# A change to a kernel

A Trainium2 kernel in Tile for eight cores. Each change is traced through the code before it is run; then its result is given, and at the end why.

## The inputs

From the reference program:

~~~python
kernel_name = 'mk_adaln_d1_jaxref_r4_543b01'
~~~

The reference program's inputs, by name, type and shape, before any split over the cores:

~~~text
L0_attn_x: bfloat16 [8, 512, 256]
L0_attn_norm_w: bfloat16 [256]
L0_attn_W_in: bfloat16 [256, 1024]
L0_attn_conv_w: bfloat16 [512, 1, 4]
L0_attn_conv_b: bfloat16 [512]
L0_attn_W_x: bfloat16 [512, 96]
L0_attn_W_dt: bfloat16 [64, 512]
L0_attn_b_dt: bfloat16 [512]
L0_attn_A_log: bfloat16 [512, 16]
L0_attn_D_skip: bfloat16 [512]
L0_attn_W_out: bfloat16 [512, 256]
L0_ffn_Wg: bfloat16 [256, 8]
L0_ffn_gamma: bfloat16 [8, 256]
L0_ffn_beta: bfloat16 [8, 256]
L0_ffn_W1: bfloat16 [8, 256, 1024]
L0_ffn_b1: bfloat16 [8, 1024]
L0_ffn_W2: bfloat16 [8, 1024, 256]
L0_ffn_b2: bfloat16 [8, 256]
L0_c: bfloat16 [8, 256]
L0_wmod: bfloat16 [256, 1536]
~~~

## The kernel

This version passes the check below.

~~~python
from contextlib import ExitStack
import concourse.bass as bass
import concourse.tile as tile
from concourse import mybir
F32 = mybir.dt.float32
BF = mybir.dt.bfloat16
F16 = mybir.dt.float16
ALU = mybir.AluOpType
AF = mybir.ActivationFunctionType
PSUM = bass.MemoryType.PSUM
L, D, DIN, S, R, KC = 512, 256, 512, 16, 64, 4
NE, F = 8, 1024
NF = F // 128
NT = L // 128
ND = DIN // 128
NC = 8
RX = R + 2 * S
CORES = ("core_a", "core_b", "hbm")
def input_shard_spec():
    return {
        "L0_attn_x": (CORES, None, None),
        "L0_c": (CORES, None),
        "L0_ffn_W1": (CORES, None, None),
        "L0_ffn_gamma": (CORES, None),
        "L0_ffn_beta": (CORES, None),
        "L0_ffn_b1": (CORES, None),
    }
def kernel(tc, ins, outs):
    with ExitStack() as es:
        _body(tc, ins, outs[0], es)
def _body(tc, ins, out, es):
    nc = tc.nc
    V, A, G, PE, SP = nc.vector, nc.scalar, nc.gpsimd, nc.tensor, nc.sync
    es.enter_context(nc.allow_non_contiguous_dma(reason="small vectors"))
    W = es.enter_context(tc.tile_pool(name="w", bufs=1))
    K = es.enter_context(tc.tile_pool(name="k", bufs=2))
    K1 = es.enter_context(tc.tile_pool(name="k1", bufs=1))
    K3 = es.enter_context(tc.tile_pool(name="k3", bufs=3))
    DR = es.enter_context(tc.tile_pool(name="dr", bufs=2, space=bass.MemoryType.DRAM))
    PD = es.enter_context(tc.tile_pool(name="pd", bufs=2, space=PSUM))
    PB = es.enter_context(tc.tile_pool(name="pb", bufs=1, space=PSUM))
    PZ = es.enter_context(tc.tile_pool(name="pz", bufs=2, space=PSUM))
    PS = es.enter_context(tc.tile_pool(name="ps", bufs=2, space=PSUM))
    def pd(shape=(128, 4, 128), dt=F32):
        return PD.tile(list(shape), dt, name="pd", tag="pd")
    def ps(shape=(128, 4, 128), dt=F32):
        return PS.tile(list(shape), dt, name="ps", tag="ps")
    def pz(shape=(128, 4, 128), dt=F32):
        return PZ.tile(list(shape), dt, name="pz", tag="pz")
    w1g = W.tile([128, NE, 2 * F], BF, name="w1g")
    every = [W.tile([128, NC, D], BF, name="every%d" % t) for t in range(NT)]
    def after(ins, *prev):
        for q in prev:
            tc.add_manual_dep(ins.ins, q.ins.name, mybir.DependencyInfo(mybir.DependencyClass.NoSync, mybir.DependencyReason.DATA),
                              reason="table order")
        return ins
    state = {"set": None, "users": []}
    def use_set(name):
        p = after(A.preload_act_table_set(name), *state["users"])
        state["set"], state["users"] = p, []
    def in_set(ins):
        state["users"].append(after(ins, state["set"]))
    cc = es.enter_context(tc.collective(replica_groups=[list(range(NC))], shared_outs=[w1g[:]] + [e[:] for e in every], sems=1 + NT))
    use_set("silu_and_others")
    def load(shape, src, name, eng=SP, dt=BF, pool=W, tag=None):
        t = pool.tile(shape, dt, name=name, tag=tag or name)
        eng.dma_start(t[:], src)
        return t
    x_sb = W.tile([128, NT, D], BF, name="x_sb")
    xsrc = ins["L0_attn_x"][0].rearrange("(t p) d -> p t d", p=128)
    c_sb = load([128, 2], ins["L0_c"][0].rearrange("(k p) -> p k", p=128), "c_sb")
    wmod = W.tile([128, 2, 1536], BF, name="wmod")
    wms = ins["L0_wmod"].rearrange("(k p) m -> p k m", p=128)
    SP.dma_start(wmod[:, :, 0:512], wms[:, :, 0:512])
    SP.dma_start(x_sb[:, 0, :], xsrc[:, 0, :])
    w_in = load([128, 2, 2 * DIN], ins["L0_attn_W_in"].rearrange("(k p) m -> p k m", p=128), "w_in")
    nw = load([128, 2], ins["L0_attn_norm_w"].rearrange("(k p) -> p k", p=128), "nw", A)
    cw_in = load([128, ND, KC], ins["L0_attn_conv_w"].rearrange("(k p) o t -> p k (o t)", p=128), "cw_in", A)
    cbr = load([ND, 128], ins["L0_attn_conv_b"].rearrange("(k p) -> k p", p=128), "cbr")
    w_x = load([128, ND, RX], ins["L0_attn_W_x"].rearrange("(k p) m -> p k m", p=128), "w_x")
    w_dt = load([R, DIN], ins["L0_attn_W_dt"][:, :], "w_dt")
    bdr = load([ND, 128], ins["L0_attn_b_dt"].rearrange("(k p) -> k p", p=128), "bdr")
    al = load([128, ND, S], ins["L0_attn_A_log"].rearrange("(k p) s -> p k s", p=128), "al")
    SP.dma_start(x_sb[:, 1:, :], xsrc[:, 1:, :])
    w1 = load([128, 2, F], ins["L0_ffn_W1"][0].rearrange("(k p) f -> p k f", p=128), "w1")
    gam = load([128, 2], ins["L0_ffn_gamma"][0].rearrange("(k p) -> p k", p=128), "gam")
    bet = load([128, 2], ins["L0_ffn_beta"][0].rearrange("(k p) -> p k", p=128), "bet")
    b1 = load([1, F], ins["L0_ffn_b1"][:, :], "b1")
    dsk = load([128, ND], ins["L0_attn_D_skip"].rearrange("(k p) -> p k", p=128), "dsk")
    SP.dma_start(wmod[:, :, 512:], wms[:, :, 512:])
    w_out = load([128, ND, D], ins["L0_attn_W_out"].rearrange("(k p) m -> p k m", p=128), "w_out")
    wg = load([128, 2, NE], ins["L0_ffn_Wg"].rearrange("(k p) e -> p k e", p=128), "wg")
    b2 = load([NE, D], ins["L0_ffn_b2"][:, :], "b2")
    w2 = []
    def load_w2(tag):
        e = len(w2)
        w2.append(load([128, NF, D], ins["L0_ffn_W2"][e].rearrange("(k p) d -> p k d", p=128), "w2_%d" % e, tag=tag))
    for e in range(4):
        load_w2("w2_%d" % e)
    ones = W.tile([128, 128], F32, name="ones")
    V.memset(ones[:], 1.0)
    mhalf = W.tile([128, 3], F32, name="mhalf")
    V.memset(mhalf[:], -0.5)
    eps5 = W.tile([128, 1], F32, name="eps5")
    V.memset(eps5[:], 1e-5)
    eps6 = W.tile([128, 1], F32, name="eps6")
    V.memset(eps6[:], 1e-6)
    ind = W.tile([ND, ND, 128], BF, name="ind")
    G.affine_select(out=ind[:], in_=ones[0:ND, :].unsqueeze(1).to_broadcast([ND, ND, 128]), compare_op=ALU.is_equal, fill=0.0, base=0,
                    pattern=[[-1, ND], [0, 128]], channel_multiplier=1)
    inv = W.tile([1, 128], BF, name="inv")
    V.memset(inv[:], 1.0 / D)
    ident_f = W.tile([128, 128], F32, name="ident_f")
    G.affine_select(out=ident_f[:], in_=ones[:], compare_op=ALU.is_equal, fill=0.0, base=0, pattern=[[-1, 128]], channel_multiplier=1)
    ident = W.tile([128, 128], BF, name="ident")
    V.tensor_copy(ident[:], ident_f[:])
    xi = W.tile([128, ND, L + KC - 1], BF, name="xi")
    G.memset(xi[:, :, 0:KC - 1], 0.0)
    def diag(dst, col, n):
        G.affine_select(out=dst, in_=col.unsqueeze(2).to_broadcast([128, n, 128]), compare_op=ALU.is_equal, fill=0.0, base=0,
                        pattern=[[0, n], [-1, 128]], channel_multiplier=1)
    th_c = W.tile([128, 2], F32, name="th_c")
    in_set(A.activation(th_c[:], c_sb[:], AF.Tanh, scale=0.5))
    sc = W.tile([128, 2], F32, name="sc")
    V.scalar_tensor_tensor(sc[:], th_c[:], 1.0, c_sb[:], ALU.add, ALU.mult)
    scf = K1.tile([128, 2, 128], F32, name="scf", tag="ot")
    scr = W.tile([128, 4, 128], BF, name="scr")
    for k in range(2):
        V.tensor_scalar(scf[:, k, :], ones[:], sc[:, k:k + 1], 0.5, ALU.mult, ALU.mult)
    V.tensor_copy(scr[:, 0:2, :], scf[:])
    V.tensor_sub(scr[:, 2:4, :], scf[:], scr[:, 0:2, :])
    mod = W.tile([128, 4, D], F32, name="mod")
    def modrows(j):
        p = PB.tile([128, 512], F32, name="pacc" if j == 2 else "py")
        for k in range(4):
            PE.matmul(p[:], scr[:, k, :], wmod[:, k % 2, j * 512:(j + 1) * 512], start=(k == 0), stop=(k == 3))
        return p
    p = modrows(0)
    sa = W.tile([128, D], F32, name="sa")
    ca1 = W.tile([128, D], F32, name="ca1")
    V.tensor_scalar_add(ca1[:], p[:, D:], 1.0)
    A.copy(sa[:], p[:, 0:D])
    win = W.tile([128, 2, 2 * DIN], BF, name="win")
    nw32 = W.tile([128, 2], F32, name="nw32")
    V.tensor_copy(nw32[:], nw[:])
    for k in range(2):
        A.activation(win[:, k, :], w_in[:, k, :], AF.Copy, scale=nw32[:, k:k + 1])
    cdiag = W.tile([128, ND * KC, 128], BF, name="cdiag")
    diag(cdiag[:], cw_in[:].rearrange("p a b -> p (a b)"), ND * KC)
    Aneg = W.tile([128, ND, S], F32, name="Aneg")
    xnT = W.tile([128, 2, L], BF, name="xnT")
    hga = W.tile([128, NT, D], F32, name="hga")
    szg = W.tile([128, NT, ND, 128], BF, name="szg")
    xc = W.tile([128, NT, ND, 128], BF, name="xc")
    xd = W.tile([RX, L], BF, name="xd")
    dts, uTs = {}, {}
    tsl = lambda t: slice(t * 128, (t + 1) * 128)
    def pre_ln(t0, t1):
        n = t1 - t0
        mv = K.tile([128, 3, 2], F32, name="mv1")
        for t in range(t0, t1):
            st = K.tile([128, 6], F32, name="st1")
            V.bn_stats(st[:], x_sb[:, t, :])
            V.bn_aggr(mv[:, t - t0, :], st[:])
        rs = K.tile([128, 3], F32, name="rs1")
        V.tensor_scalar_add(rs[:, 0:n], mv[:, 0:n, 1], 1e-5)
        G.tensor_tensor(rs[:, 0:n], rs[:, 0:n], mhalf[:, 0:n], ALU.pow)
        yield
        ss = K.tile([128, 3], F32, name="ss1")
        for t in range(t0, t1):
            j = t - t0
            xh = K1.tile([128, D], F32, name="xh1")
            V.tensor_scalar(xh[:], x_sb[:, t, :], mv[:, j, 0:1], rs[:, j:j + 1], ALU.subtract, ALU.mult)
            V.tensor_mul(xh[:], xh[:], ca1[:])
            V.tensor_add(hga[:, t, :], xh[:], sa[:])
            sq = K1.tile([128, D], BF, name="sq1")
            A.activation(sq[:], hga[:, t, :], AF.Square, accum_out=ss[:, j:j + 1])
            yield
        V.tensor_scalar(ss[:, 0:n], ss[:, 0:n], 1.0 / D, 1e-5, ALU.mult, ALU.add)
        G.tensor_tensor(ss[:, 0:n], ss[:, 0:n], mhalf[:, 0:n], ALU.pow)
        for t in range(t0, t1):
            xn = K1.tile([128, D], BF, name="xn1")
            V.tensor_scalar_mul(xn[:], hga[:, t, :], ss[:, t - t0:t - t0 + 1])
            p = (pz if t else ps)([128, 2, 128], BF)
            for k in range(2):
                PE.transpose(p[:, k, :], xn[:, k * 128:(k + 1) * 128], ident[:])
            V.tensor_copy(xnT[:, :, tsl(t)], p[:])
            yield
    def proj_x(t, pool):
        p = pool()
        for k in range(ND):
            for j in range(2):
                PE.matmul(p[:, k, :], win[:, j, tsl(k)], xnT[:, j, tsl(t)], start=(j == 0), stop=(j == 1))
        return p
    def put_x(t, p):
        A.copy(xi[:, :, KC - 1 + t * 128:KC - 1 + (t + 1) * 128], p[:])
    def proj_z(t, pool):
        p = pool()
        for k in range(ND):
            for j in range(2):
                PE.matmul(p[:, k, :], win[:, j, DIN + k * 128:DIN + (k + 1) * 128], xnT[:, j, tsl(t)], start=(j == 0), stop=(j == 1))
        return p
    def conv(t, pool):
        p = pool()
        PE.matmul(p[:], cbr[:], ind[:], start=True, stop=False)
        for k in range(ND):
            for j in range(KC):
                PE.matmul(p[:, k, :], cdiag[:, k * KC + j, :], xi[:, k, t * 128 + j:t * 128 + j + 128], start=False, stop=(k == ND - 1 and j == KC - 1))
        return p
    def silu(dst, p):
        in_set(A.activation(dst, p[:], AF.Silu))
    def pre_dt(t):
        p = ps([RX, 128])
        for k in range(ND):
            PE.matmul(p[:], w_x[:, k, :], xc[:, t, k, :], start=(k == 0), stop=(k == ND - 1))
        yield
        V.tensor_copy(xd[:, tsl(t)], p[:])
        p = ps()
        PE.matmul(p[:], bdr[:], ind[:], start=True, stop=False)
        yield
        for k in range(ND):
            PE.matmul(p[:, k, :], w_dt[:, tsl(k)], xd[0:R, tsl(t)], start=False, stop=(k == ND - 1))
        p2 = ps([128, S])
        PE.matmul(p2[:], xd[:, tsl(t)], ident[0:RX, R:R + S], start=True, stop=True)
        crep = creps[t] = K.tile([128, S, 128], BF, name="crep")
        cd = DR.tile([S, 128], BF, name="cd")
        SP.dma_start(cd[:], xd[R + S:R + 2 * S, tsl(t)])
        SP.dma_start(crep[:], cd[:].unsqueeze(0).to_broadcast([128, S, 128]))
        yield
        bt = K1.tile([128, S], BF, name="bt")
        V.tensor_copy(bt[:], p2[:])
        xm = K1.tile([128, ND, 128], F32, name="xm")
        V.tensor_scalar_min(xm[:], p[:], 40.0)
        yield
        A.activation(xm[:], xm[:], AF.Exp)
        in_set(A.activation(xm[:], xm[:], AF.Ln, bias=ones[:, 0:1]))
        bd = bds[t] = K.tile([128, S, 128], BF, name="bd")
        diag(bd[:], bt[:], S)
        yield
        dt = dts[t] = K.tile([128, ND, 128], F32, name="dt")
        V.tensor_max(dt[:], p[:], xm[:])
        u = K1.tile([128, ND, 128], BF, name="u")
        V.tensor_mul(u[:], dt[:], xc[:, t])
        yield
        p = ps([128, ND, 128], BF)
        for k in range(ND):
            PE.transpose(p[:, k, :], u[:, k, :], ident[:])
        yield
        uTs[t] = K.tile([128, DIN], BF, name="uT")
        V.tensor_copy(uTs[t][:], p[:].rearrange("p k d -> p (k d)"))
        yield
    bds, creps = {}, {}
    hls, dAs, crs, pys, pds, hss, hcs = {}, {}, {}, {}, {}, {}, {}
    def exps(g):
        i, q = divmod(g, 4)
        t, k = divmod(i, ND)
        if q == 0:
            dAs[i] = K3.tile([128, S, 128], F16, name="dA")
        dA = dAs[i]
        for s in range(q * 4, q * 4 + 4):
            A.activation(dA[:, s, :], dts[t][:, k, :], AF.Exp, scale=Aneg[:, k, s:s + 1])
    def first(g):
        i, q = divmod(g, 4)
        t, k = divmod(i, ND)
        dA = dAs[i]
        if t == 0:
            V.memset(dA[:, q * 4:q * 4 + 4, 0:1], 0.0)
        elif q == 3:
            crs[i] = K.tile([128, S], BF, name="cr")
            V.tensor_mul(crs[i][:], dA[:, :, 0], hls[t - 1, k][:])
            V.memset(dA[:, :, 0:1], 0.0)
    def dbu(g):
        i, q = divmod(g, 4)
        t, k = divmod(i, ND)
        qs = slice(q * 4, q * 4 + 4)
        p = pds[g] = pd()
        PE.matmul(p[:], uTs[t][:, tsl(k)], bds[t][:, qs, :], start=True, stop=(t == 0))
        if t > 0:
            PE.matmul(p[:, :, 0], ident[:], crs[i][:, qs], start=False, stop=True)
    def scan(g):
        i, q = divmod(g, 4)
        t, k = divmod(i, ND)
        if q % 2 == 0:
            hss[g // 2] = K3.tile([128, 8, 128], BF, name="hs")
        hs = hss[g // 2]
        a = (q % 2) * 4
        V.tensor_tensor_scan(hs[:, a:a + 4, :].rearrange("p a b -> p (a b)"), dAs[i][:, q * 4:q * 4 + 4, :].rearrange("p a b -> p (a b)"),
                             pds[g][:].rearrange("p a b -> p (a b)"), 0.0, ALU.mult, ALU.add)
    def hmulc(m):
        i, q = divmod(m, 2)
        t, k = divmod(i, ND)
        hs = hss[m]
        if t < NT - 1:
            if q == 0:
                hls[t, k] = K.tile([128, S], BF, name="hl%d" % k)
            G.tensor_copy(hls[t, k][:, q * 8:q * 8 + 8], hs[:, :, 127])
        hc = hcs[m] = K3.tile([128, 8, 128], BF, name="hc")
        (V if m >= NG // 2 - 2 else G).tensor_mul(hc[:], hs[:], creps[t][:, q * 8:q * 8 + 8, :])
    def ysum(m):
        i, q = divmod(m, 2)
        t, k = divmod(i, ND)
        if k == 0 and q == 0:
            pys[t] = PB.tile([128, ND, 128], F32, name="py")
        py = pys[t]
        if q == 0:
            PE.matmul(py[:, k, :], ddiag[:, k, :], xc[:, t, k, :], start=True, stop=False)
        for s in range(8):
            PE.matmul(py[:, k, :], ident[:], hcs[m][:, s, :], start=False, stop=(q == 1 and s == 7))
    x1s, h2s, xes, cwTs, r2s = {}, {}, {}, {}, {}
    def rstd(var, eps, name):
        r = K.tile([128, 1], F32, name=name)
        in_set(A.activation(r[:], var, AF.Ln, bias=eps[:]))
        A.activation(r[:], r[:], AF.Exp, scale=-0.5)
        return r
    def post(t):
        yg = K1.tile([128, ND, 128], BF, name="yg")
        V.tensor_mul(yg[:], pys[t][:], szg[:, t])
        yield
        po = ps([128, D])
        for k in range(ND):
            PE.matmul(po[:], yg[:, k, :], w_out[:, k, :], start=(k == 0), stop=(k == ND - 1))
        yield
        x1 = K.tile([128, D], F32, name="x1")
        V.tensor_add(x1[:], po[:], hga[:, t, :])
        st = K1.tile([128, 6], F32, name="st2")
        mv = K.tile([128, 2], F32, name="mv2")
        V.bn_stats(st[:], x1[:])
        V.bn_aggr(mv[:], st[:])
        yield
        rs = rstd(mv[:, 1:2], eps5, "rs2")
        yield
        h2 = K1.tile([128, D], F32, name="h2")
        V.tensor_scalar(h2[:], x1[:], mv[:, 0:1], rs[:], ALU.subtract, ALU.mult)
        E2 = V
        E2.tensor_mul(h2[:], h2[:], cb1)
        E2.tensor_add(h2[:], h2[:], sb)
        yield
        p = ps([128, 2, 128])
        for k in range(2):
            PE.transpose(p[:, k, :], h2[:, tsl(k)], ident_f[:])
        st = K.tile([128, 6], F32, name="st3")
        mv = K.tile([128, 2], F32, name="mv3")
        V.bn_stats(st[:], h2[:])
        V.bn_aggr(mv[:], st[:])
        yield
        h2T = K1.tile([128, 2, 128], F32, name="h2T")
        V.tensor_copy(h2T[:], p[:])
        rs3 = rstd(mv[:, 1:2], eps6, "rs3")
        yield
        p = ps([128, NE])
        for k in range(2):
            PE.matmul(p[:], h2T[:, k, :], wg32[:, k, :], start=(k == 0), stop=(k == 1))
        xh3 = K1.tile([128, D], F32, name="xh3")
        V.tensor_scalar(xh3[:], h2[:], mv[:, 0:1], rs3[:], ALU.subtract, ALU.mult)
        xp = K1.tile([128, D], BF, name="xp")
        V.tensor_scalar_add(xp[:], xh3[:], 1.0)
        yield
        scs = K1.tile([128, NE], F32, name="scs")
        V.tensor_copy(scs[:], p[:])
        m8 = K.tile([128, 8], F32, name="m8")
        V.max(m8[:], scs[:])
        nm = K.tile([128, 1], F32, name="nm")
        V.tensor_scalar_mul(nm[:], m8[:, 0:1], -1.0)
        yield
        ex = K.tile([128, NE], F32, name="ex")
        A.activation(ex[:], scs[:], AF.Exp, bias=nm[:])
        yield
        sm = K.tile([128, 1], F32, name="sm")
        V.scalar_tensor_tensor(ex[:], scs[:], m8[:, 1:2], ex[:], ALU.is_ge, ALU.mult, accum_out=sm[:])
        V.reciprocal(sm[:], sm[:])
        cw = K.tile([128, NE], BF, name="cw")
        V.tensor_scalar_mul(cw[:], ex[:], sm[:])
        yield
        dg = K1.tile([128, NE, 128], BF, name="dg")
        diag(dg[:], cw[:], NE)
        p = ps([NE, 128])
        PE.matmul(p[:], cw[:], ident[:], start=True, stop=True)
        yield
        cwT = K.tile([NE, 128], BF, name="cwT")
        V.tensor_copy(cwT[:], p[:])
        xe = K.tile([128, 2, NE, 128], BF, name="xe")
        xes[t], cwTs[t], r2s[t] = xe, cwT, x1
        for q in range(2):
            pp = [ps(), ps()]
            for k in range(2):
                PE.matmul(pp[k][:], xp[:, tsl(k)], dg[:, q * 4:q * 4 + 4, :], start=True, stop=True)
            yield
            V.tensor_copy(xe[:, 0, q * 4:q * 4 + 4, :], pp[0][:])
            A.copy(xe[:, 1, q * 4:q * 4 + 4, :], pp[1][:])
            if q == 0:
                if t == 0:
                    cc.wait_inc(cc.sems[0], 16, acquire=[w1g[:]])
                moe_q.append(moe(t))
            yield
        G.tensor_mul(h2[:], h2[:], gb)
        G.tensor_add(x1[:], h2[:], x1[:])
        yield
    paccs, moe_q = {}, []
    def moe(t):
        pacc, xe = PB.tile([128, D], F32, name="pacc"), xes[t]
        def second(m, hb):
            e, q = divmod(m, 2)
            for j in range(4):
                ft = q * 4 + j
                PE.matmul(pacc[:], hb[:, j, :], w2[e][:, ft, :], start=False, stop=(e == NE - 1 and ft == NF - 1))
        def relu(m):
            hb = hbs[m] = K3.tile([128, 4, 128], BF, name="hb")
            A.activation(hb[:], pm.pop(m)[:], AF.Relu)
        pm, hbs, n = {}, {}, 2 * NE
        for m in range(n + 2):
            if m < n:
                e, q = divmod(m, 2)
                p = pm[m] = pz()
                for j in range(4):
                    ft = q * 4 + j
                    for k in range(2):
                        PE.matmul(p[:, j, :], w1g[:, e, k * F + ft * 128:k * F + (ft + 1) * 128], xe[:, k, e, :], start=(k == 0), stop=(k == 1))
            if 0 < m <= n:
                relu(m - 1)
            if m == 2:
                PE.matmul(pacc[:], cwTs[t][:], b2[:], start=True, stop=False)
            if m > 1:
                second(m - 2, hbs[m - 2])
            yield
        paccs[t] = pacc
        fin(t)
        yield
    def fin(t):
        ot = K1.tile([128, D], F32, name="ot")
        FE = V if t == NT - 1 else G
        V.tensor_mul(ot[:], paccs[t][:], gb)
        ob = K.tile([128, D], BF, name="ob")
        FE.tensor_add(ob[:], ot[:], r2s[t][:])
        cc.remote_dma_broadcast_einops(every[t][:], ob[:], remote_sem=cc.sems[1 + t], repeat="R p f -> S p R f")
    def put(t):
        cc.wait_inc(cc.sems[1 + t], 16, acquire=[every[t][:]])
        SP.dma_start(out[:, tsl(t), :].rearrange("r p d -> p r d"), every[t][:])
    sb, cb1, ga, gb = mod[:, 1, :], mod[:, 2, :], mod[:, 0, :], mod[:, 3, :]
    wg32 = W.tile([128, 2, NE], F32, name="wg32")
    def fold_m():
        gam32 = W.tile([128, 2], F32, name="gam32")
        V.tensor_copy(gam32[:], gam[:])
        bmg = W.tile([128, 2], F32, name="bmg")
        V.tensor_sub(bmg[:], bet[:], gam32[:])
        V.tensor_scalar_mul(bmg[:], bmg[:], 1.0 / D)
        mfold = W.tile([128, 2, 2, 128], BF, name="mfold")
        for kp in range(2):
            for k in range(2):
                if k == kp:
                    V.tensor_scalar(mfold[:, kp, k, :], ident_f[:], gam32[:, k:k + 1], bmg[:, k:k + 1], ALU.mult, ALU.add)
                else:
                    V.tensor_scalar_mul(mfold[:, kp, k, :], ones[:], bmg[:, kp:kp + 1])
        yield
        folds.append(mfold)
    folds = []
    def fold_w1():
        mfold = folds[0]
        w1m = K1.tile([128, 2, F], BF, name="w1m", tag="win_raw")
        for k in range(2):
            for hf in range(2):
                p = pz([128, 512])
                sl = slice(hf * 512, hf * 512 + 512)
                for kp in range(2):
                    PE.matmul(p[:], mfold[:, kp, k, :], w1[:, kp, sl], start=(kp == 0), stop=False)
                PE.matmul(p[:], inv[:], b1[:, sl], start=False, stop=True)
                yield
                if hf:
                    A.copy(w1m[:, k, sl], p[:])
                else:
                    V.tensor_copy(w1m[:, k, sl], p[:])
                yield
        cc.remote_dma_broadcast_einops(w1g[:], w1m[:].rearrange("p k f -> p (k f)"), remote_sem=cc.sems[0], repeat="R p f -> S p R f")
        load_w2("w1")
        yield
    def mod_rest():
        for j in (1, 2):
            p = modrows(j)
            A.copy(mod[:, 2 * j - 2:2 * j, :], p[:].rearrange("p (a d) -> p a d", a=2))
            yield
        V.tensor_scalar_add(cb1, cb1, 1.0)
    def clampgate(g):
        sg = K1.tile([128, D], F32, name="cgs", tag="xh3")
        V.tensor_scalar(sg[:], g, 0.0, 2.0, ALU.is_ge, ALU.mult)
        ab = K1.tile([128, D], F32, name="cga", tag="ot")
        V.scalar_tensor_tensor(ab[:], g, -1.0, g, ALU.mult, ALU.max)
        V.tensor_scalar_max(ab[:], ab[:], 0.25)
        V.scalar_tensor_tensor(g, sg[:], -1.0, ab[:], ALU.add, ALU.mult)
    def gates():
        for tag in ("wmod", "cdiag", "win"):
            load_w2(tag)
        clampgate(ga)
        yield
        clampgate(gb)
        yield
        for k in range(ND):
            V.tensor_mul(w_out[:, k, :], w_out[:, k, :], ga)
            yield
        V.tensor_copy(wg32[:], wg[:])
    def hga_rest(t):
        G.tensor_mul(hga[:, t, :], hga[:, t, :], ga)
        yield
        G.tensor_add(hga[:, t, :], hga[:, t, :], x_sb[:, t, :])
        yield
    def run(*gens):
        for g in gens:
            for _ in g:
                pass
    def chain(*gens):
        for g in gens:
            yield from g
    warm = W.tile([128, 512], BF, name="warm")
    V.memset(warm[:], 0.0)
    wp = pd()
    with tc.high_priority(offset=-3000):
        for _ in range(24):
            PE.matmul(wp[:], warm[:, 0:128], warm[:], start=True, stop=True)
    with tc.high_priority(offset=-250):
        run(mod_rest(), fold_m())
    dskb = W.tile([128, ND], BF, name="dskb")
    V.tensor_copy(dskb[:], dsk[:])
    ddiag = W.tile([128, ND, 128], BF, name="ddiag")
    diag(ddiag[:], dskb[:], ND)
    LA, NG = 6, 64
    run(pre_ln(0, 1))
    p = proj_x(0, ps)
    put_x(0, p)
    pc = conv(0, ps)
    silu(xc[:, 0], pc)
    pzz = proj_z(0, ps)
    silu(szg[:, 0], pzz)
    run(pre_ln(1, NT))
    for t in range(1, NT):
        put_x(t, proj_x(t, pz))
    use_set("natural_log_exp_and_others")
    in_set(A.activation(Aneg[:], al[:], AF.Exp))
    V.tensor_scalar_mul(Aneg[:], Aneg[:], -1.0)
    with tc.high_priority(offset=300):
        run(pre_dt(0))
    dbu(0)
    for g in range(LA):
        exps(g)
    pcs, pzs = {}, {}
    for t, pool in ((1, pz), (2, ps), (3, None)):
        pcs[t] = conv(t, pool or (lambda: PB.tile([128, ND, 128], F32, name="pacc")))
        pzs[t] = proj_z(t, pool or (lambda: PB.tile([128, ND, 128], F32, name="py")))
    E = mybir.EngineType
    es.enter_context(tc.manual_schedule(engines={E.PE, E.Activation, E.DVE, E.Pool}))
    use_set("silu_and_others")
    for t in range(1, NT):
        silu(xc[:, t], pcs[t])
    for t in range(1, NT):
        silu(szg[:, t], pzs[t])
    use_set("natural_log_exp_and_others")
    sides = [(1, gates()), (5, pre_dt(1)), (8, fold_w1()), (0, hga_rest(0)), (17, pre_dt(2)), (24, hga_rest(1)), (33, pre_dt(3)), (40, hga_rest(2)), (44, hga_rest(3))]
    post_q = iter(())
    credit = 0.0
    def step_side(g):
        while sides and sides[0][0] <= g:
            try:
                next(sides[0][1])
                return
            except StopIteration:
                sides.pop(0)
    def step_moe():
        while moe_q:
            try:
                next(moe_q[0])
                return
            except StopIteration:
                moe_q.pop(0)
    ne, nf = LA, 0
    def more_exps(n, cap):
        nonlocal ne
        while n and ne < min(cap, NG) and ne // 16 in dts and not (ne // 16 > 0 and ne // 16 not in uTs):
            exps(ne)
            ne += 1
            n -= 1
    def more_first(upto):
        nonlocal nf
        while nf < upto:
            first(nf)
            nf += 1
    for g in range(NG):
        ready = ne
        step_side(g)
        next(post_q, None)
        if g + 1 < NG:
            if g >= 15 and nf < (g + 1) // 4 * 4 + 4:
                run(*([x[1] for x in sides[:1]] if (g + 1) // 16 not in uTs else []))
                more_exps(4, (g + 1) // 4 * 4 + 4)
                more_first((g + 1) // 4 * 4 + 4)
            dbu(g + 1)
        more_exps(1, g + LA + 1)
        more_first(ready if g > 12 else g + 1)
        scan(g)
        if g % 3 == 2:
            more_exps(1, g + LA + 1)
        if g < 16:
            step_side(g)
        next(post_q, None)
        if g % 2:
            hmulc(g // 2)
            if g >= 3:
                m = g // 2 - 1
                ysum(m)
                if m % 8 == 7:
                    run(post_q)
                    post_q = post(m // 8)
        credit += 1.05
        while credit >= 1:
            credit -= 1
            step_moe()
    run(post_q)
    step_moe()
    step_moe()
    ysum(NG // 2 - 1)
    post_q = post(NT - 1)
    n = 0
    while next(post_q, 1) != 1:
        n += 1
        if n % 3:
            step_moe()
    while moe_q:
        step_moe()
    for t in range(NT):
        put(t)
~~~

## The check

Each version is built for the chip and then run in the instruction-level simulator with its race detector on. The run must end, and the outputs must be finite and agree with the reference within bounds. A version can fail by a data race, a semaphore race, a deadlock, NaN or inf, wrong values, a read of memory that it has not written, or a refusal by the build. The simulator fills memory that was never written with NaN and refuses most reads of bytes that still belong to an earlier tile. Tile gives a tile its slot at its first write; tiles of one tag take their slots in the order in which the code first writes them, while other ready work may be reordered; a deadlock over slots is found when the kernel is built. The race detector takes semaphore waits and drains, with what follows from them, as order. Queue order serves between TensorE's matmuls and transposes, except in the row-tile case below; on another engine it does not order a compute instruction's write after an earlier compute instruction's read, whatever the distance. It also counts as data races, when nothing orders them, two engines on one PSUM bank and 32-partition quadrant, reads included; two matmuls from different row tiles of one tiling mode into one bank and quadrant; and two Pool instructions in which different Q7 cores both read or both write the same 16 partitions, the cores being counted from each operand's start partition. A wait on an engine's compute instruction covers its earlier compute instructions. Most reads of SBUF or PSUM bytes last written under another tensor's name are refused, padding included.

## Change 1, to the kernel above

~~~diff
--- before.py
+++ after.py
@@ -237,6 +237,9 @@
         bd = bds[t] = K.tile([128, S, 128], BF, name="bd")
         diag(bd[:], bt[:], S)
         yield
+        if t == 1:
+            yield
+            yield
         dt = dts[t] = K.tile([128, ND, 128], F32, name="dt")
         V.tensor_max(dt[:], p[:], xm[:])
         u = K1.tile([128, ND, 128], BF, name="u")
@@ -462,7 +465,9 @@
                 sl = slice(hf * 512, hf * 512 + 512)
                 for kp in range(2):
                     PE.matmul(p[:], mfold[:, kp, k, :], w1[:, kp, sl], start=(kp == 0), stop=False)
+                    yield
                 PE.matmul(p[:], inv[:], b1[:, sl], start=False, stop=True)
+                yield
                 yield
                 if hf:
                     A.copy(w1m[:, k, sl], p[:])
@@ -551,7 +556,7 @@
     for t in range(1, NT):
         silu(szg[:, t], pzs[t])
     use_set("natural_log_exp_and_others")
-    sides = [(1, gates()), (5, pre_dt(1)), (8, fold_w1()), (0, hga_rest(0)), (17, pre_dt(2)), (24, hga_rest(1)), (33, pre_dt(3)), (40, hga_rest(2)), (44, hga_rest(3))]
+    sides = [(1, gates()), (5, pre_dt(1)), (0, hga_rest(0)), (8, fold_w1()), (17, pre_dt(2)), (24, hga_rest(1)), (33, pre_dt(3)), (40, hga_rest(2)), (44, hga_rest(3))]
     post_q = iter(())
     credit = 0.0
     def step_side(g):
@@ -584,6 +589,8 @@
         ready = ne
         step_side(g)
         next(post_q, None)
+        if 18 <= g < 24:
+            next(post_q, None)
         if g + 1 < NG:
             if g >= 15 and nf < (g + 1) // 4 * 4 + 4:
                 run(*([x[1] for x in sides[:1]] if (g + 1) // 16 not in uTs else []))
~~~

### Trace

1. The hunks, in order:
   - `pre_dt`: two more `yield`s for t == 1, between `diag(bd...)` and `V.tensor_max(dt...)`; a `ps` tile `p` and K1 tile `xm` stay live across them.
   - `fold_w1`: a `yield` after each `kp` matmul and one more after the `inv` matmul; a `pz` bank stays open across them.
   - `sides`: `hga_rest(0)` now stands before `fold_w1()`.
   - Main loop: an additional `next(post_q, None)` for g = 18..23.

   No operand, shape or tag changes. What changes is the order on PE, Activation, DVE and Pool, which `tc.manual_schedule(engines=...)` covers, so trace order is the order on those queues.

2. `gates()`: six yields, then `wg32`. `step_side` runs twice per trip while g < 16. At g=1..3 it takes steps 1–6, and at g=4 it ends and is popped; `pre_dt(1)` has threshold 5.

3. `pre_dt(1)` had 8 yields and now has 10: g=5 takes 1–2, g=6 3–4, g=7 5–6, g=8 7–8, g=9 9–10. `uTs[1]` is set in step 10, at g=9. Is that too late for `exps(16)`? After trip g, `ne` is g+7, so ne=16 comes up in `more_exps` at g=10. `ne // 16 not in uTs` is then false, so it proceeds. `dbu(16)` is traced at g=15, also later.

4. Can a live `ps` slot be taken during the extra yields? The other user in the loop is `post`, which begins only when `m % 8 == 7`: m=7, g=17. No `ps` tile is first written at g=7..8 outside `pre_dt(1)`. This closes.

5. `hga_rest(0)` now runs at g=10, both steps. It reads `ga`, clamped by g=1, and `x_sb`. Its consumer is `V.tensor_add(x1[:], po[:], hga[:, t, :])` in `post(0)`, at g=18 or later. Tile tracks that cross-engine dependence. This closes.

6. `fold_w1` per (k, hf): two kp yields, two after `inv`, one after the copy, so 5; four groups give 20, and the send plus `load_w2("w1")` come in step 21. Before, there were 2 per group and the send in step 9. Timetable now: g=11 pops `hga_rest(0)` and takes steps 1–2; g=12 3–4; g=13 5–6; g=14 7–8; g=15 9–10. From g=16 there is one step per trip: g=16 is 11, g=22 is 17, g=25 is 20, g=26 is 21. So `cc.remote_dma_broadcast_einops(w1g[:], ... remote_sem=cc.sems[0]` is traced at g=26. In the old code `fold_w1` began at g=9, and step 9, with the send, fell at g=13.

7. Where is the matching wait? `post(0)` is set at the end of g=17. Its yields: yg 1, po 2, x1 3, rs 4, h2 5, transposes 6, rs3 7, xp 8, nm 9, ex 10, cw 11, dg 12, first `pp` pair 13. Step 14 does the copies, `cc.wait_inc(cc.sems[0], 16, acquire=[w1g[:]])` and `moe_q.append(moe(t))`. With three steps per trip: g=18 1–3, g=19 4–6, g=20 7–9, g=21 10–12, g=22 13–14. The wait is traced at g=22, four trips before the send. Without the fourth hunk two steps per trip would put it at g=24, still ahead of g=26.

8. Does that order merely look bad, or does it block? At the end of g=22 `step_moe()` runs the first trip of `moe(0)`: `PE.matmul(p[:, j, :], w1g[:, e, ...], xe[...])`. These read `w1g`, acquired by the wait, so PE stands there until `sems[0]` is raised. At that point fold is at step 17: group k=1, hf=1 has its two `mfold` matmuls, but `PE.matmul(p[:], inv[:], b1[:, sl], ..., stop=True)` is step 18, at g=23. It sits behind the moe matmuls on PE. The final `w1m` copy needs it, and the send needs that copy.

9. Could another core supply the increment? All eight cores run the same program with `replica_groups=[list(range(NC))]`, so every PE is at the same place and no core has sent. MATMULs start and complete in program order, as the Trainium skill's TensorE page says; only LDWEIGHTS is pulled ahead. The `inv` matmul cannot overtake. The engine that carries `wait_inc` is not printed; the PE readers of `w1g` close the cycle whichever it is.

10. Remaining places: `pz` has two slots; the open fold tile holds one, moe m=0 the other, and m=1 at g=23 needs fold's, whose copy at g=25 is traced later: a second block of the same kind. `pre_dt(2)` starts at g=27 and is `sides[0]` at g=31, so the `run(...)` there would finish it.

11. Forecast: the wait for `w1g` and its PE readers precede the PE work that the broadcast of `w1g` needs, on all cores and on every schedule. A deadlock is expected, whether found at build or in simulation; no race or wrong value comes before it.

Verdict before the run: it deadlocks (chance of passing: 3 in 100).

### Result

The version deadlocked.

~~~text
concourse.bass_interp.DeadlockException: Deadlock detected!
 Core 0 deadlocked waiting for Sem101 (collective_0_88), sem=0 is_ge 16 in instruction I-5075
 Core 0 deadlocked waiting for Sem107 (DVE_88), sem=150 is_ge 157 in instruction I-1274
 Core 4 dea
~~~

## Trying a fix

Steps 6 to 8 found this fault. Core 0's Sem101, 0 against 16 in I-5075, fits their `sems[0]`; DVE_88 at 150 of 157 in I-1274 is likely a follower. The added `fold_w1` yields set it off. The send must precede the first `moe(0)` matmul, so `post(0)` finishes the fold before its declaration.

~~~diff
--- before.py
+++ after.py
@@ -393,4 +393,5 @@
             if q == 0:
                 if t == 0:
+                    run(fold_q)
                     cc.wait_inc(cc.sems[0], 16, acquire=[w1g[:]])
                 moe_q.append(moe(t))
@@ -557,5 +558,6 @@
         silu(szg[:, t], pzs[t])
     use_set("natural_log_exp_and_others")
-    sides = [(1, gates()), (5, pre_dt(1)), (0, hga_rest(0)), (8, fold_w1()), (17, pre_dt(2)), (24, hga_rest(1)), (33, pre_dt(3)), (40, hga_rest(2)), (44, hga_rest(3))]
+    fold_q = fold_w1()
+    sides = [(1, gates()), (5, pre_dt(1)), (0, hga_rest(0)), (8, fold_q), (17, pre_dt(2)), (24, hga_rest(1)), (33, pre_dt(3)), (40, hga_rest(2)), (44, hga_rest(3))]
     post_q = iter(())
     credit = 0.0
~~~

At g=22 the fold's steps 18 to 21 now precede `moe(0)`, and its last `pz` tile is copied first. `pre_dt(2)` then runs at g=23 to 30, so `uTs[2]` exists before `dbu(32)`. The new risk is `ps`: at g=23 the first `pre_dt(2)` tile stands beside two `pp` tiles. The DVE copy of `pp[0]` frees a slot for `pp[1]` without later PE work, so this should close. Chance of passing: 88 in 100.

The patched version passed the check.

The run confirms that draining `fold_q` before the acquire closes the fault and that the `ps` overlap at g=23 blocks nothing (the patched version was not run on a chip). The patch cures. It gives up the spread of fold steps 18 to 21 over g=23 to 26 and keeps all the yields. Two sentences of the try need correcting. The `fold_w1` yields alone do not set the fault off: with the old start at g=9 the send would be traced at g=22, in the `step_side` that precedes any wait of that trip. In this change those yields come together with the start moved to g=11 by the `pre_dt` yields and the `sides` swap. And the second `pp` pair is written at g=22, in step 15 of `post(0)`, so at g=23 the copy of its `pp[0]` frees a slot for the first `pre_dt(2)` tile, not for `pp[1]`. No other place needs mending. That `DVE_88` is a follower stays a guess, and no hunk was tested alone.

## Why change 1 failed

The deciding rule is from the Trainium skill: matmuls start and complete in program order, which here is trace order under `tc.manual_schedule`. A matmul that feeds the broadcast must therefore stand before the first one that reads its buffer. In the original kernel the send came at g=13, well ahead of those readers. The build gave the failing version this PE order, so a hang is to be expected on a chip too (inferred, not run).

The trace in hindsight. The forecast was right; steps 6 to 8 decided it. One count in step 7 is short: with three steps per trip, g=22 takes steps 13 to 15 of `post(0)`, not 13 and 14. The wait in step 14 stays at g=22. Step 9's open doubt, which engine carries `wait_inc`, is settled: the call executes nothing and holds no engine, and the later reads of `w1g` wait.

Step 10 is false in "m=1 at g=23 needs fold's": `relu(0)` is on Activation, needs only the m=0 matmuls and frees the m=0 slot, and slots come from a free pool. So "a second block of the same kind" does not follow; the message, from the simulator, also shows that the build got past slot allocation. In the patched version the last fold copy is traced at g=22, before the first moe tile, so the overlap is gone.

To carry over. When yields are added to interleaved generators under a manual schedule, recount the trip of each broadcast's last producing matmul and of the first matmul that reads the broadcast buffer. The producer must be traced first on the same in-order engine. The same holds for every other link of the producing chain, such as the `w1m` copies: none may stand on its queue behind an instruction that depends on a read of that buffer, as the last copy at g=25 stood behind `relu(0)` at g=23.
